# A change to a kernel

A Trainium2 kernel in raw Bass. Each change is traced through the code before it is run; then its result is given, and at the end why.

## The inputs

From the reference program:

~~~python
kernel_name = 'mk_decoder_postln_d1_seqx_r8_d43e91'
~~~

The reference program's inputs, by name, type and shape:

~~~text
x: float32 [8, 128, 256]
ctx_2048: float32 [8, 128, 256]
L0_attn_W: float32 [512, 256]
L0_attn_b: float32 [512]
L0_xattn_time_decay: float32 [256]
L0_xattn_time_first: float32 [256]
L0_ffn_W_up: float32 [1024, 256]
L0_ffn_b_up: float32 [1024]
L0_ffn_W_down: float32 [128, 1024]
L0_ffn_b_down: float32 [128]
L0_ffn_W_q: float32 [1024, 128]
L0_ffn_keys: float32 [8, 45, 2, 64]
L0_ffn_down_embed: float32 [2048, 128]
L0_ffn_up_embed: float32 [2048, 256]
~~~

## The kernel

This version passes the check below. Parts that the changes do not touch are left out, as marked.

~~~python
from contextlib import ExitStack
import concourse.bass as bass
from concourse import mybir
F32 = mybir.dt.float32
BF16 = mybir.dt.bfloat16
I32 = mybir.dt.int32
U32 = mybir.dt.uint32
ALU = mybir.AluOpType
ACT = mybir.ActivationFunctionType
AX_X = mybir.AxisListType.X
P = 128
def seq(which, *names):
    out = []
    for n in names:
        out.append((which, n) if isinstance(n, str) else (which, *n))
    return out
def rng(name, a, b):
    return [(name, i) for i in range(a, b)]
def gat(a, b):
    o = []
    for i in range(a, b):
        o += [("gather", i)]
        if i:
            o += [("gather_sum", i - 1)]
    if b == 8:
        o += [("gather_sum", 7)]
    return o
def spr(n):
    return [("rowT", n)] * (n >= 2) + [("wcols", n), ("spread", 2 * n), ("spread", 2 * n + 1)]
MIX_CHAIN = seq("m", "load", "attn", ("mean", 0), ("var", 0), "wkv1", "wkv2", "wkv3", ("mean", 1), ("var", 1),
          *rng("up", 0, 4), "down", "query", ("sim", 0), ("sim", 1), ("best", 0), ("best", 1))
MIX = MIX_CHAIN + seq("m", *rng("z", 0, 8), "choose", "rows")
EXP = seq("e", "slots", "keep", *rng("zrest", 0, 4), "col", ("rowT", 0), *rng("row", 0, 4), ("rowT", 1), *gat(0, 8), "weigh",
          *spr(0), *spr(1), *spr(2), *spr(3), ("outp", 0), ("outp", 1), ("out_stats", 0), ("out_stats", 1), ("out_norm", 0), ("out_norm", 1), "store")
BODY = (seq("m", "load", "attn") + seq("e", "slots", "keep", ("zrest", 0), ("zrest", 1), "col")
        + seq("m", ("mean", 0)) + seq("e", ("zrest", 2), ("zrest", 3), ("rowT", 0)) + seq("m", ("var", 0))
        + seq("e", ("rowT", 1)) + seq("m", "wkv1") + seq("e", *rng("row", 0, 4), *gat(0, 2)) + seq("m", "wkv2")
        + seq("e", *gat(2, 4)) + seq("m", "wkv3")+ seq("e", *gat(4, 6)) + seq("m", ("mean", 1)) + seq("e", *gat(6, 8))
        + seq("m", ("var", 1)) + seq("e", "weigh", ("wcols", 0), ("wcols", 1)) + seq("m", *rng("up", 0, 4))
# ... lines 40 to 42 left out
def decoder_kernel(nc, xT_in, ctxT_in, attn_WT, attn_b, time_decay, time_first, W_upT, b_up, W_downT, b_down,
                   W_qT, keys_T, down_embed_T, up_embed, out, a_scratch):
    D, TOK = xT_in.shape
    T = out.shape[1]
    KC = D // P
    PAR = 2
    GT = PAR * T
    GROUPS = TOK // GT
    SEQ = KC * PAR
    CROSS = W_upT.shape[1]
    CC = CROSS // P
    QC = W_qT.shape[1] // P
    HH, DK, PH, NK = keys_T.shape
    HEADS = QC
    HALVES = 2
    K8 = 8
    SLOTS = HEADS * K8
    NB = 16
    NROW = P
    BANKP = 16
    NBANK = T // BANKP
    NQ = 4
    QP = T // NQ
    EPS = 1e-5
    NEG = -1e38
    half_rows = (slice(0, SLOTS), slice(SLOTS, 2 * SLOTS))
    assert 2 * SLOTS == P and PAR * NB * BANKP == 512 and D == 256
    with ExitStack() as ctx:
        def sb(name, shape, dt):
            return ctx.enter_context(nc.sbuf_tensor(name, shape, dt))
        def sem(name):
            return ctx.enter_context(nc.semaphore(name))
        wa = sb("wa", [P, KC, 2 * D], F32)
        ba = sb("ba", [P, 2 * KC], F32)
        ba_half = sb("ba_half", [P, 2 * KC], F32)
        decay = sb("decay", [P, KC], F32)
        first = sb("first", [P, KC], F32)
        w_neg = sb("w_neg", [P, KC], F32)
        wup = sb("wup", [P, KC, CROSS], F32)
        bup = sb("bup", [P, CC], F32)
        bup_half = sb("bup_half", [P, CC], F32)
        wdn = sb("wdn", [P, CC, P], F32)
        bdn = sb("bdn", [P, 1], F32)
        wq = sb("wq", [P, QC * P], F32)
        keys = sb("keys", [P, PH, HH * NK], F32)
        deT = sb("deT", [P, NROW, NB], F32)
        ue = sb("ue", [P, NB, D], F32)
        ident = sb("ident", [P, P], F32)
        mean_w = sb("mean_w", [P, P], F32)
        row_id = sb("row_id", [P, 1], F32)
        iota_a = sb("iota_a", [P, NROW // 2, QP], BF16)
        iota8 = sb("iota8", [P, K8], F32)
        minus_half = sb("minus_half", [P, 1], F32)
        eps = sb("eps", [P, 1], F32)
        half = sb("half", [P, 1], F32)
        start_pat = sb("start_pat", [P, SEQ, T], F32)
        decay_pat = sb("decay_pat", [P, SEQ, T], F32)
        warm = sb("warm", [P, 1], F32)
        xT = sb("xT", [P, KC, GT], F32)
        vT = sb("vT", [P, KC, GT], F32)
        gates = sb("gates", [P, SEQ, T], F32)
# ... lines 104 to 106 left out
        W = KC * GT
        aa = sb("aa", [P, W + 1], F32)
# ... lines 109 to 113 left out
        eb = scr[:, 0:2 * W]
        ea = scr[:, 2 * W:4 * W]
        uk = scr[:, 4 * W:5 * W]
        q = scr[:, 5 * W:6 * W]
        kv = scr[:, 6 * W:7 * W]
        num = scr[:, 7 * W:8 * W]
# ... lines 120 to 122 left out
        bb = sb("bb", [P, W + 1], F32)
# ... lines 124 to 127 left out
        NS = PAR * SLOTS
# ... lines 129 to 149 left out
        Z = sb("Z", [P, NB, GT], F32)
        Zr = sb("Zr", [P, NB, GT], F32)
        A = Zr[:, :, :].rearrange("p b (r t) -> p r b t", r=PAR)
# ... lines 153 to 157 left out
        wcol = sb("wcol", [P, 2, 3, PAR * NB, QP], BF16)
# ... lines 159 to 165 left out
        Z_hi = Z[:, :, :].bitcast(BF16).rearrange("p b (t e) -> p b t e", e=2)
        Zr_hi = Zr[:, :, :].bitcast(BF16).rearrange("p b (t e) -> p b t e", e=2)
        bank = [ctx.enter_context(nc.psum_tensor(f"bank{i}", [P, 512], F32)) for i in range(8)]
        ps_pair = (bank[1], bank[2])
        ps_out = (bank[0], bank[1])
        ps_ring = (bank[3], bank[4], bank[6], bank[7])
        ps_ln = bank[5]
        s_x = sem("x_loaded")
        s_ctx = sem("ctx_loaded")
        s_w = [sem(f"weights_loaded{i}") for i in range(6)]
        s_const = sem("constants_ready")
        s_cst_pool = sem("pool_constants")
        s_neg = sem("decay_exp")
        s_params = sem("params_ready")
        s_gv = sem("gates_values_ready")
        s_setup = sem("decay_rate_ready")
# ... lines 182 to 185 left out
        s_cen = sem("centred_ready")
        s_sq = sem("squares_ready")
        s_var = sem("variance_ready")
        s_ve = sem("variance_eps_ready")
        s_rstd = sem("rstd_ready")
        s_ln = sem("ln_ready")
        s_pmax = sem("running_max_ready")
# ... lines 193 to 196 left out
        s_eb = sem("update_factors_ready")
        s_eax = sem("output_exponents_ready")
        s_ea = sem("output_factors_ready")
        s_up = sem("up_ready")
        s_act_h = sem("tanh_h_ready")
        s_h1 = sem("h1_ready")
        s_down = sem("down_ready")
# ... lines 204 to 218 left out
        s_zst = sem("z_stored")
        s_zr = sem("z_rest_ready")
# ... lines 221 to 230 left out
        s_out = sem("out_ready")
# ... lines 232 to 234 left out
        s_store = sem("out_stored")
        BASE, DMA_BASE = 1, 16
        primed = (s_keep, s_y, s_slotT, s_abpT, s_zst, s_g, s_a, s_ast, s_out, s_ob)
        def emit(eng, pieces, restart=None):
            def run(order, mix, exp):
                for which, name, *arg in order:
                    if name in pieces:
                        pieces[name](mix if which == "m" else exp, *arg)
                if restart:
                    restart()
            run(MIX, 0, None)
            with eng.Fori(0, GROUPS - 1) as g:
                run(BODY, g + 1, g)
            run(EXP, None, GROUPS - 1)
        block = ctx.enter_context(nc.Block())
        @block.sync
        def _(sp):
            sp.dma_start(wa[:, :, :], attn_WT.rearrange("(k p) d -> p k d", p=P)).then_inc(s_w[0], 16)
            sp.dma_start(ba[:, :], attn_b).then_inc(s_w[0], 16)
            sp.dma_start(decay[:, :], time_decay).then_inc(s_w[1], 16)
            sp.dma_start(first[:, :], time_first).then_inc(s_w[1], 16)
            sp.dma_start(bup[:, :], b_up).then_inc(s_w[1], 16)
            sp.dma_start(wup[:, :, :], W_upT.rearrange("(k p) d -> p k d", p=P)).then_inc(s_w[2], 16)
            sp.dma_start(wdn[:, :, :], W_downT.rearrange("(k p) d -> p k d", p=P)).then_inc(s_w[3], 16)
            sp.dma_start(bdn[:, :], b_down).then_inc(s_w[3], 16)
            sp.dma_start(wq[:, :], W_qT).then_inc(s_w[4], 16)
            sp.wait_ge(s_cst_pool, 2)
            for hh in range(HH):
                sp.dma_start(keys[hh * DK:(hh + 1) * DK, :, hh * NK:(hh + 1) * NK], keys_T[hh]).then_inc(s_w[4], 16)
            sp.dma_start(deT[:, :, :].rearrange("p a b -> p (a b)"), down_embed_T).then_inc(s_w[5], 16)
            sp.dma_start(ue[:, :, :].rearrange("p b d -> p (b d)"),
                         up_embed.rearrange("(a b) d -> a (b d)", b=NB)).then_inc(s_w[5], 16)
            def rows(g):
                sp.wait_ge(s_abp, g + 1)
                sp.dma_start(a_scratch[bass.ds(g, 1), :, :].rearrange("o t s -> t (o s)"), a16[:, :]).then_inc(s_scr, 16)
                sp.wait_ge(s_g, g * NBANK + BASE)
                sp.wait_ge(s_scr, g * 16 + 16)
                sp.dma_start(oh_row[:, :, :].rearrange("p t s -> p (t s)"),
                             a_scratch[bass.ds(g, 1), :, :].rearrange("o t s -> o (t s)").broadcast_to([P, T * P])
                             ).then_inc(s_ib, 16)
            def store(g):
                sp.wait_ge(s_ob, g * PAR + PAR + BASE)
                sp.dma_start(out.rearrange("(g r) t d -> g t r d", r=PAR)[bass.ds(g, 1)].rearrange("o t r d -> (o t) r d"),
                             ob[:, :, :]).then_inc(s_store, 16)
            emit(sp, dict(rows=rows, store=store))
            sp.wait_ge(s_store, 16 * GROUPS + DMA_BASE)
        @block.gpsimd
        def _(pool):
            for s in primed:
                pool.sem_inc(s, BASE)
            pool.sem_inc(s_store, DMA_BASE)
            nc.gpsimd.memset(keys[:, :, :], 0.0).then_inc(s_cst_pool, 1)
            nc.gpsimd.memset(ident[:, :], 0.0).then_inc(s_cst_pool, 1)
            nc.gpsimd.memset(minus_half[:, :], -0.5)
            nc.gpsimd.memset(eps[:, :], EPS)
            nc.gpsimd.memset(half[:, :], 0.5)
            nc.gpsimd.memset(mean_w[:, :], 1.0 / D)
            nc.gpsimd.memset(wcol[:, :, :, :, :], 0.0)
            nc.gpsimd.memset(pmax[:, 0:1], 0.0)
            nc.gpsimd.memset(aa[:, 0:1], 0.0)
            nc.gpsimd.memset(bb[:, 0:1], 0.0)
            nc.gpsimd.memset(gates[:, :, 0:1], 0.0)
            nc.gpsimd.memset(start_pat[:, :, :], 0.0).then_inc(s_cst_pool, 1)
            pool.wait_ge(s_cst_pool, 3)
            nc.gpsimd.memset(start_pat[:, :, 0:1], NEG)
            nc.gpsimd.iota(row_id[:, :], [[0, 1]], base=0, channel_multiplier=1, allow_small_or_imprecise_dtypes=True)
            nc.gpsimd.iota(iota8[:, :], [[1, K8]], base=0, channel_multiplier=0, allow_small_or_imprecise_dtypes=True)
            nc.gpsimd.iota(iota_a[:, :, :], [[1, NROW // 2], [0, QP]], base=0, channel_multiplier=0,
                           allow_small_or_imprecise_dtypes=True)
            nc.gpsimd.affine_select(out=ident[:, :], in_=ident[:, :], compare_op=ALU.not_equal, fill=1.0,
                                    base=0, pattern=[[-1, P]], channel_multiplier=1).then_inc(s_const, 1)
            def load(g):
                pool.wait_ge(s_y, g * 2 + BASE)
                cols = bass.ds(g * GT, GT)
                pool.dma_start(xT[:, :, :], xT_in.rearrange("(k p) t -> p k t", p=P)[:, :, cols]).then_inc(s_x, 16)
                pool.dma_start(vT[:, :, :], ctxT_in.rearrange("(k p) t -> p k t", p=P)[:, :, cols]).then_inc(s_ctx, 16)
            def wkv1(g):
                pool.wait_ge(s_pmax, g + 1)
                nc.gpsimd.tensor_tensor(pt[:, :], pmax[:, 0:W], start_pat[:, :, :].rearrange("p s t -> p (s t)"),
                                        ALU.add).then_inc(s_pt, 1)
            def zrest(g, n):
                c = slice(n * NB // NQ, (n + 1) * NB // NQ)
                pool.wait_ge(s_zr, g * NQ + n + 1)
                nc.gpsimd.tensor_tensor(Z_hi[:, c, :, 0], Zr[:, c, :], Zr_hi[:, c, :, 1],
                                        ALU.subtract).then_inc(s_zl, 1)
            emit(pool, dict(load=load, wkv1=wkv1, zrest=zrest))
        @block.scalar
        def _(act):
            act.wait_ge(s_w[1], 48)
            act.wait_ge(s_w[0], 32)
            nc.scalar.activation(w_neg[:, :], decay[:, :], ACT.Exp)
            nc.scalar.mul(ba_half[:, :], ba[:, :], 0.5)
            nc.scalar.mul(bup_half[:, :], bup[:, :], 0.5).then_inc(s_neg, 1)
            act.wait_ge(s_neg, 1)
            act.wait_ge(s_const, 1)
            act.wait_ge(s_w[3], 32)
            def attn(g):
                act.wait_ge(s_params, g * 2 + 1)
                for k in range(KC):
                    last = nc.scalar.activation(tanh_gv[:, k * GT:(k + 1) * GT], ps_ring[0][:, k * GT:(k + 1) * GT], ACT.Tanh,
                                                bias=ba_half[:, k:k + 1], scale=0.5)
                last.then_inc(s_tanh, 1)
                act.wait_ge(s_params, g * 2 + 2)
                for k in range(KC):
                    last = nc.scalar.activation(tanh_gv[:, W + k * GT:W + (k + 1) * GT],
                                                ps_ring[1][:, k * GT:(k + 1) * GT], ACT.Tanh,
                                                bias=ba[:, KC + k:KC + k + 1])
                act.wait_ge(s_tanh, g + 1)
                nc.scalar.activation(gates[:, :, 1:T], tanh_gv[:, 0:W].rearrange("p (s t) -> p s t", t=T)[:, :, 1:T],
                                     ACT.Identity, bias=half[:, 0:1], scale=0.5).then_inc(s_gv, 1)
            def mean(g, n):
                act.wait_ge(s_cen, g * 2 + n + 1)
                nc.scalar.activation(sq[:, :, :], (x1, x2)[n][:, :, :], ACT.Square).then_inc(s_sq, 1)
            def var(g, n):
                act.wait_ge(s_var, g * 2 + n + 1)
                nc.scalar.activation(rstd[:, :], ps_ln[:, GT:2 * GT], ACT.Sqrt, bias=eps[:, 0:1]).then_inc(s_rstd, 1)
            def wkv1(g):
                act.wait_ge(s_ln, g * 2 + 1)
                for c in range(KC):
                    last = nc.scalar.activation(uk[:, c * GT:(c + 1) * GT], x1[:, c, :], ACT.Identity,
                                                bias=first[:, c:c + 1])
                last.then_inc(s_uk, 1)
                act.wait_ge(s_ebx, g + 1)
                nc.scalar.activation(eb, eb, ACT.Exp).then_inc(s_eb, 1)
                act.wait_ge(s_eax, g + 1)
                nc.scalar.activation(ea, ea, ACT.Exp).then_inc(s_ea, 1)
            def keep(g):
                act.wait_ge(s_ln, g * 2 + 2)
                act.wait_ge(s_out, g * PAR + BASE)
                nc.scalar.copy(x2keep[:, :, :], x2[:, :, :]).then_inc(s_keep, 1)
            def up(g, j):
                act.wait_ge(s_up, g * (CC // 2) + j + 1)
                for c in (2 * j, 2 * j + 1):
                    ps = ps_ring[j][:, (c % 2) * GT:(c % 2 + 1) * GT]
                    nc.scalar.activation(hz[:, c, :], ps, ACT.Identity, bias=bup_half[:, c:c + 1], scale=0.5)
                    last = nc.scalar.activation(h1[:, c, :], ps, ACT.Tanh, bias=bup_half[:, c:c + 1], scale=0.5)
                last.then_inc(s_act_h, 1)
            def down(g):
                act.wait_ge(s_down, g + 1)
                nc.scalar.activation(hT[:, :], ps_ln[:, 0:GT], ACT.Identity, bias=bdn[:, 0:1]).then_inc(s_h, 1)
            def query(g):
                for j in range(QC // 2):
                    act.wait_ge(s_q, g * (QC // 2) + j + 1)
                    nc.scalar.copy(qT[:, 2 * j:2 * j + 2, :].rearrange("p c t -> p (c t)"),
                                   ps_ring[j][:, :]).then_inc(s_qT, 1)
            def z(g, n):
                act.wait_ge(s_z, g * NBANK + n + 1)
                if n == 0:
                    act.wait_ge(s_g, g * NBANK + BASE)
                nc.scalar.copy(Z[:, 2 * n:2 * n + 2, :].rearrange("p b t -> p (b t)"),
                               ps_ring[n % 4][:, :]).then_inc(s_zst, 1)
            def choose(g):
                act.wait_ge(s_top, g + 1)
                nc.scalar.activation(esc[:, :, :], esc[:, :, :], ACT.Exp).then_inc(s_esc, 1)
            def slots(g):
                act.wait_ge(s_abpT, g + 1 + BASE)
                nc.scalar.copy(aT[:, :], ps_ln[:, 0:T])
                nc.scalar.copy(bT[:, :], ps_ln[:, T:2 * T])
                nc.scalar.copy(pT[:, :], ps_ln[:, 2 * T:3 * T]).then_inc(s_slotT, 1)
            def weigh(g):
                act.wait_ge(s_m, g + 1)
                nc.scalar.activation(tw[:, :], zs[:, :], ACT.Tanh).then_inc(s_tw, 1)
            def spread(g, n):
                act.wait_ge(s_a, g * NBANK + n + 1 + BASE)
                nc.scalar.copy(A[:, :, :, n * BANKP:(n + 1) * BANKP].rearrange("p r b t -> p t r b"),
                               ps_pair[n % 2][:, :].rearrange("p (t r b) -> p t r b", t=BANKP, r=PAR)
                               ).then_inc(s_ast, 1)
            def out_stats(g, r):
                if r == PAR - 1:
                    act.wait_ge(s_vo, g * PAR + PAR)
                    nc.scalar.activation(vo[:, :], mv[:, :, 1], ACT.Sqrt, bias=eps[:, 0:1]).then_inc(s_ro, 1)
# ... lines 406 to 408 left out
        def _(dve):
            carriers = [0]
            def carry_wait():
                nc.vector.memset(spare[:, carriers[0]:carriers[0] + 1], 0.0)
                carriers[0] += 1
            def stepper(step_sem, per_group):
                count = [0]
                def step(g, ins, before_plain=False):
                    count[0] += 1
                    ins.then_inc(step_sem, 1)
                    dve.wait_ge(step_sem, g * per_group + count[0])
                    if before_plain:
                        carry_wait()
                def restart():
                    assert count[0] in (0, per_group), count[0]
                    count[0] = 0
                return step, restart
            mix_step, mix_restart = stepper(s_mix_step, 26)
            exp_step, exp_restart = stepper(s_exp_step, 9)
            def flat2(t):
                return t[:, :, :].rearrange("p k t -> p (k t)")
            def mean(g, n):
                dve.wait_ge(s_mean, g * 2 + n + 1)
                nc.vector.tensor_tensor((x1, x2)[n][:, :, :], y[:, :, :],
                                        ps_ln[:, 0:GT].unsqueeze(1).broadcast_to([P, KC, GT]),
                                        ALU.subtract).then_inc(s_cen, 1)
            def var(g, n):
                d = (x1, x2)[n]
                dve.wait_ge(s_cen, g * 2 + n + 1)
                dve.wait_ge(s_rstd, g * 2 + n + 1)
                mix_step(g, nc.vector.reciprocal(rstd[:, :], rstd[:, :]))
                nc.vector.tensor_tensor(d[:, :, :], d[:, :, :], rstd[:, :].unsqueeze(1).broadcast_to([P, KC, GT]),
                                        ALU.mult).then_inc(s_ln, 1)
            def attn(g):
                dve.wait_ge(s_gv, g + 1)
                mix_step(g, nc.vector.tensor_tensor_scan(flat2(y), gates[:, :, :].rearrange("p s t -> p (s t)"),
                                                         tanh_gv[:, W:2 * W], 0.0, ALU.mult, ALU.add))
                nc.vector.tensor_tensor(y[:, :, :], y[:, :, :], xT[:, :, :], ALU.add).then_inc(s_y, 1)
            k = flat2(x1)
            def wkv1(g):
                dve.wait_ge(s_ln, g * 2 + 1)
                nc.vector.tensor_tensor_scan(pmax[:, 1:W + 1], decay_pat[:, :, :].rearrange("p s t -> p (s t)"),
                                             k, 0.0, ALU.add, ALU.max).then_inc(s_pmax, 1)
                dve.wait_ge(s_pmax, g + 1)
                nc.vector.tensor_tensor(eb[:, W:2 * W], k, pmax[:, 1:W + 1], ALU.subtract)
                dve.wait_ge(s_pt, g + 1)
                for c in range(KC):
                    last = nc.vector.scalar_tensor_tensor(
                        eb[:, c * GT:(c + 1) * GT], pt[:, c * GT:(c + 1) * GT], w_neg[:, c:c + 1],
                        pmax[:, 1 + c * GT:1 + (c + 1) * GT], ALU.add, ALU.subtract)
                last.then_inc(s_ebx, 1)
                dve.wait_ge(s_ebx, g + 1)
                dve.wait_ge(s_uk, g + 1)
                mix_step(g, nc.vector.tensor_tensor(q, pt[:, :], uk, ALU.max))
                nc.vector.tensor_tensor(ea[:, 0:W], pt[:, :], q, ALU.subtract)
                nc.vector.tensor_tensor(ea[:, W:2 * W], uk, q, ALU.subtract).then_inc(s_eax, 1)
            def wkv2(g):
                dve.wait_ge(s_eb, g + 1)
                dve.wait_ge(s_ctx, g * 16 + 16)
                mix_step(g, nc.vector.tensor_tensor(kv, eb[:, W:2 * W], flat2(vT), ALU.mult))
                dve.wait_ge(s_keep, g + BASE)
                nc.vector.tensor_tensor_scan(aa[:, 1:W + 1], eb[:, 0:W], kv, 0.0, ALU.mult, ALU.add)
                nc.vector.tensor_tensor_scan(bb[:, 1:W + 1], eb[:, 0:W], eb[:, W:2 * W], 0.0, ALU.mult, ALU.add)
            def wkv3(g):
                dve.wait_ge(s_ea, g + 1)
                mix_step(g, nc.vector.tensor_tensor(num, ea[:, W:2 * W], flat2(vT), ALU.mult))
                nc.vector.tensor_tensor(uk, ea[:, 0:W], aa[:, 0:W], ALU.mult)
                mix_step(g, nc.vector.tensor_tensor(den, ea[:, 0:W], bb[:, 0:W], ALU.mult))
                nc.vector.tensor_tensor(num, num, uk, ALU.add)
                mix_step(g, nc.vector.tensor_tensor(den, den, ea[:, W:2 * W], ALU.add))
                mix_step(g, nc.vector.reciprocal(den, den))
                mix_step(g, nc.vector.tensor_tensor(num, num, den, ALU.mult))
                nc.vector.tensor_tensor(flat2(y), num, k, ALU.add).then_inc(s_y, 1)
            def up(g, j):
                dve.wait_ge(s_act_h, g * (CC // 2) + j + 1)
                c = slice(2 * j, 2 * j + 2)
                nc.vector.scalar_tensor_tensor(h1[:, c, :], h1[:, c, :], 1.0, hz[:, c, :],
                                               ALU.add, ALU.mult).then_inc(s_h1, 1)
            def halves_best(g, r):
                dve.wait_ge(s_sim, g * PAR + r + 1)
# ... lines 489 to 500 left out
            def choose(g):
# ... lines 502 to 540 left out
                nc.vector.tensor_tensor(abp[:, 2, :].rearrange("p (s k) -> p s k", k=K8), esc[:, :, :],
                                        esum[:, :].unsqueeze(2).broadcast_to([P, PAR * HEADS, K8]),
                                        ALU.mult).then_inc(s_abp, 1)
            def rowT(g, n):
                dve.wait_ge(s_a, g * NBANK + max(n - 1, 0) * 2 + BASE)
                for hf, src in ((0, aT), (1, aT_hi)):
                    last = nc.vector.tensor_tensor(
                        oh_rowT[:, n % 2, hf * NROW // 2:(hf + 1) * NROW // 2, :],
                        src[:, n * QP:(n + 1) * QP].unsqueeze(1).broadcast_to([P, NROW // 2, QP]),
                        iota_a[:, :, :], ALU.is_equal)
                last.then_inc(s_ohrT, 1)
            def col(g):
                dve.wait_ge(s_slotT, g + 1 + BASE)
                dve.wait_ge(s_a, g * NBANK + BASE)
                nc.vector.tensor_scalar(aT_hi[:, :], aT[:, :], -float(NROW // 2), None, ALU.add)
                for n in range(NQ):
                    last = nc.vector.tensor_tensor(
                        oh_col[:, :, n * QP:(n + 1) * QP],
                        bT[:, n * QP:(n + 1) * QP].unsqueeze(1).broadcast_to([P, NB, QP]),
                        iota_a[:, 0:NB, :], ALU.is_equal)
                exp_step(g, last)
            def zrest(g, n):
                if n == 0:
                    dve.wait_ge(s_out, g * PAR + BASE)
                c = slice(n * NB // NQ, (n + 1) * NB // NQ)
                dve.wait_ge(s_zst, g * NBANK + 2 * n + 2 + BASE)
                nc.vector.tensor_tensor(Zr[:, c, :], Z[:, c, :], Z_hi[:, c, :, 1], ALU.subtract).then_inc(s_zr, 1)
            def row(g, n):
                dve.wait_ge(s_ib, g * 16 + 16)
                o = oh_row[:, n * QP:(n + 1) * QP, :]
                nc.vector.tensor_scalar(o, o, row_id[:, 0:1], None, ALU.is_equal).then_inc(s_ohr, 1)
            def gather(g, n):
                dve.wait_ge(s_g, g * NBANK + n + 1 + BASE)
                if n >= 2:
                    dve.wait_ge(s_gsum, g * NBANK + n - 1)
                ps = ps_pair[n % 2][:, :].rearrange("p (t r b) -> p t r b", t=BANKP, r=PAR)
                for r, rows in enumerate(half_rows):
                    last = nc.vector.tensor_tensor(
                        zsel[rows, n % 2, :, :], ps[rows, :, r, :],
                        oh_col[rows, :, n * BANKP:(n + 1) * BANKP].rearrange("p b t -> p t b"), ALU.mult)
                last.then_inc(s_gused, 1)
            def gather_sum(g, n):
                dve.wait_ge(s_gused, g * NBANK + n + 1)
                nc.vector.tensor_reduce(zs[:, n * BANKP:(n + 1) * BANKP], zsel[:, n % 2, :, :], AX_X,
                                        ALU.add).then_inc(s_gsum, 1)
            def weigh(g):
                dve.wait_ge(s_gsum, g * NBANK + NBANK)
                nc.vector.scalar_tensor_tensor(zs[:, :], zs[:, :], 0.5, pT[:, :], ALU.mult, ALU.mult).then_inc(s_m, 1)
                dve.wait_ge(s_tw, g + 1)
                exp_step(g, nc.vector.scalar_tensor_tensor(wr[:, 0, :], tw[:, :], 1.0, zs[:, :], ALU.add, ALU.mult))
                exp_step(g, nc.vector.tensor_copy(w3[:, 0, :], wr[:, 0, :]))
                exp_step(g, nc.vector.tensor_tensor(wr[:, 1, :], wr[:, 0, :], w3[:, 0, :], ALU.subtract))
                exp_step(g, nc.vector.tensor_copy(w3[:, 1, :], wr[:, 1, :]))
                exp_step(g, nc.vector.tensor_tensor(w3[:, 2, :], wr[:, 1, :], w3[:, 1, :], ALU.subtract))
# ... lines 595 to 603 left out
            def out_stats(g, r):
                dve.wait_ge(s_out, g * PAR + r + 1 + BASE)
                exp_step(g, nc.vector.bn_stats(stats[:, r, :], ps_out[r][:, 0:D]), True)
                nc.vector.bn_aggr(mv[:, r, :], stats[:, r, :]).then_inc(s_vo, 1)
            def out_norm(g, r):
                if r == 0:
                    dve.wait_ge(s_ro, g + 1)
                    exp_step(g, nc.vector.reciprocal(vo[:, :], vo[:, :]))
                dve.wait_ge(s_store, g * 16 + DMA_BASE)
                nc.vector.tensor_scalar(ob[:, r, :], ps_out[r][:, 0:D], mv[:, r, 0:1], vo[:, r:r + 1],
                                        ALU.subtract, ALU.mult).then_inc(s_ob, 1)
            dve.wait_ge(s_const, 1)
            dve.wait_ge(s_neg, 1)
            nc.vector.tensor_scalar(w_neg[:, :], w_neg[:, :], -1.0, None, ALU.mult).then_inc(s_setup, 1)
            dve.wait_ge(s_setup, 1)
            for c in range(KC):
                sl = slice(c * PAR, (c + 1) * PAR)
                nc.vector.tensor_scalar(decay_pat[:, sl, :], start_pat[:, sl, :], w_neg[:, c:c + 1], None, ALU.add)
            def restart():
                mix_restart()
                exp_restart()
            emit(dve, dict(attn=attn, mean=mean, var=var, wkv1=wkv1, wkv2=wkv2, wkv3=wkv3, up=up, best=halves_best,
                           choose=choose, rowT=rowT, col=col, zrest=zrest, row=row, gather=gather,
                           gather_sum=gather_sum, weigh=weigh, wcols=wcols, out_stats=out_stats, out_norm=out_norm), restart)
        @block.tensor
        def _(pe):
            def mm(out_, lhsT, rhs, start, stop):
                return nc.tensor.matmul(out_, lhsT, rhs, start=start, stop=stop)
            pe.wait_ge(s_const, 1)
            pe.wait_ge(s_w[0], 32)
            pe.wait_ge(s_w[2], 16)
            pe.wait_ge(s_w[3], 32)
            pe.wait_ge(s_w[4], 48)
            pe.wait_ge(s_w[5], 32)
            def attn(g):
                pe.wait_ge(s_x, g * 16 + 16)
                pe.wait_ge(s_zst, g * NBANK + BASE)
                for d in range(2 * KC):
                    for k in range(KC):
                        last = mm(ps_ring[d // KC][:, (d % KC) * GT:(d % KC + 1) * GT],
                                  wa[:, k, d * P:(d + 1) * P], xT[:, k, :], k == 0, k == KC - 1)
                    if d % KC == KC - 1:
                        last.then_inc(s_params, 1)
            def mean(g, n):
                pe.wait_ge(s_slotT, g + BASE)
                pe.wait_ge(s_y, g * 2 + n + 1 + BASE)
                for k in range(KC):
                    last = mm(ps_ln[:, 0:GT], mean_w[:, :], y[:, k, :], k == 0, k == KC - 1)
                last.then_inc(s_mean, 1)
            def var(g, n):
                pe.wait_ge(s_sq, g * 2 + n + 1)
                for k in range(KC):
                    last = mm(ps_ln[:, GT:2 * GT], mean_w[:, :], sq[:, k, :], k == 0, k == KC - 1)
                last.then_inc(s_var, 1)
            def up(g, j):
                pe.wait_ge(s_ln, g * 2 + 2)
                for c in (2 * j, 2 * j + 1):
                    for k in range(KC):
                        last = mm(ps_ring[j][:, (c % 2) * GT:(c % 2 + 1) * GT],
                                  wup[:, k, c * P:(c + 1) * P], x2[:, k, :], k == 0, k == KC - 1)
                last.then_inc(s_up, 1)
            def down(g):
                for c in range(CC):
                    if c % 2 == 0:
                        pe.wait_ge(s_h1, g * (CC // 2) + c // 2 + 1)
                    last = mm(ps_ln[:, 0:GT], wdn[:, c, :], h1[:, c, :], c == 0, c == CC - 1)
                last.then_inc(s_down, 1)
            def query(g):
                pe.wait_ge(s_h, g + 1)
                for c in range(QC):
                    last = mm(ps_ring[c // 2][:, (c % 2) * GT:(c % 2 + 1) * GT],
                              wq[:, c * P:(c + 1) * P], hT[:, :], True, True)
                    if c % 2:
                        last.then_inc(s_q, 1)
            def sim(g, r):
                pe.wait_ge(s_qT, g * (QC // 2) + QC // 2)
                for c in range(QC):
                    hf, hp = c // (QC // 2), c % (QC // 2)
                    last = mm(ps_ring[2 * r + hf][:, hp * HH * NK:(hp + 1) * HH * NK],
                              qT[:, c, r * T:(r + 1) * T], keys[:, c, :], True, True)
                last.then_inc(s_sim, 1)
            def z(g, n):
                if n == 0:
                    pe.wait_ge(s_simused, g * PAR + PAR)
                if n >= 4:
                    pe.wait_ge(s_zst, g * NBANK + n - 3 + BASE)
                for j in range(2):
                    last = mm(ps_ring[n % 4][:, j * GT:(j + 1) * GT], deT[:, :, 2 * n + j], hT[:, :], True, True)
                last.then_inc(s_z, 1)
            def slots(g):
                pe.wait_ge(s_abp, g + 1)
                for i in range(3):
                    last = nc.tensor.transpose(ps_ln[:, i * T:(i + 1) * T], abp[:, i, :], ident[:, :])
                last.then_inc(s_abpT, 1)
            def gather(g, n):
                if n == 0:
                    pe.wait_ge(s_zl, g * NQ + NQ)
                    pe.wait_ge(s_ast, g * NBANK + BASE)
                    pe.wait_ge(s_ob, g * PAR + BASE)
# ... lines 703 to 741 left out
def kernel(x, ctx_2048, L0_attn_W, L0_attn_b, L0_xattn_time_decay, L0_xattn_time_first, L0_ffn_W_up, L0_ffn_b_up,
# ... lines 743 to 746 left out
    def lay(a):
        return np.ascontiguousarray(a)
    def cols(a):
        a = np.asarray(a)
        return lay(a.reshape(-1, P).T)
    x, ctx_2048 = np.asarray(x), np.asarray(ctx_2048)
    B, T, D = x.shape
# ... lines 754 to 772 left out
    args = [nc.dram_tensor(name, a.shape, mybir.dt.from_np(a.dtype), kind="ExternalInput").ap()
            for name, a in arrays.items()]
    out = nc.dram_tensor("out", (B, T, D), F32, kind="ExternalOutput").ap()
    a_scratch = nc.dram_tensor("a_scratch", (B // 2, T, P), BF16, kind="Internal").ap()
# ... lines 777 to 779 left out
~~~

## The check

Each version is built for the chip and then run in the instruction-level simulator with its race detector on. The run must end, and the outputs must be finite and agree with the reference within bounds. A version can fail by a data race, a semaphore race, a deadlock, NaN or inf, wrong values, a read of memory that it has not written, or a refusal by the build. The simulator fills memory that was never written with NaN and refuses most reads of bytes that still belong to an earlier tile.

## Change 1, to the kernel above

~~~diff
--- before.py
+++ after.py
@@ -32,8 +32,8 @@
 MIX = MIX_CHAIN + seq("m", *rng("z", 0, 8), "choose", "rows")
 EXP = seq("e", "slots", "keep", *rng("zrest", 0, 4), "col", ("rowT", 0), *rng("row", 0, 4), ("rowT", 1), *gat(0, 8), "weigh",
           *spr(0), *spr(1), *spr(2), *spr(3), ("outp", 0), ("outp", 1), ("out_stats", 0), ("out_stats", 1), ("out_norm", 0), ("out_norm", 1), "store")
-BODY = (seq("m", "load", "attn") + seq("e", "slots", "keep", ("zrest", 0), ("zrest", 1), "col")
-        + seq("m", ("mean", 0)) + seq("e", ("zrest", 2), ("zrest", 3), ("rowT", 0)) + seq("m", ("var", 0))
+BODY = (seq("m", "load") + seq("e", *rng("zrest", 0, 4)) + seq("m", "attn") + seq("e", "slots", "keep", "col")
+        + seq("m", ("mean", 0)) + seq("e", ("rowT", 0)) + seq("m", ("var", 0))
         + seq("e", ("rowT", 1)) + seq("m", "wkv1") + seq("e", *rng("row", 0, 4), *gat(0, 2)) + seq("m", "wkv2")
         + seq("e", *gat(2, 4)) + seq("m", "wkv3")+ seq("e", *gat(4, 6)) + seq("m", ("mean", 1)) + seq("e", *gat(6, 8))
         + seq("m", ("var", 1)) + seq("e", "weigh", ("wcols", 0), ("wcols", 1)) + seq("m", *rng("up", 0, 4))
@@ -92,12 +92,10 @@
         row_id = sb("row_id", [P, 1], F32)
         iota_a = sb("iota_a", [P, NROW // 2, QP], BF16)
         iota8 = sb("iota8", [P, K8], F32)
-        minus_half = sb("minus_half", [P, 1], F32)
         eps = sb("eps", [P, 1], F32)
         half = sb("half", [P, 1], F32)
         start_pat = sb("start_pat", [P, SEQ, T], F32)
         decay_pat = sb("decay_pat", [P, SEQ, T], F32)
-        warm = sb("warm", [P, 1], F32)
         xT = sb("xT", [P, KC, GT], F32)
         vT = sb("vT", [P, KC, GT], F32)
         gates = sb("gates", [P, SEQ, T], F32)
@@ -170,11 +168,21 @@
         ps_out = (bank[0], bank[1])
         ps_ring = (bank[3], bank[4], bank[6], bank[7])
         ps_ln = bank[5]
+        s_x_first = sem("x_of_first_group_loaded")
+        s_ctx_first = sem("ctx_of_first_group_loaded")
         s_x = sem("x_loaded")
         s_ctx = sem("ctx_loaded")
-        s_w = [sem(f"weights_loaded{i}") for i in range(6)]
-        s_const = sem("constants_ready")
-        s_cst_pool = sem("pool_constants")
+        s_bias = sem("biases_loaded")
+        s_w_attn = sem("attention_weights_loaded")
+        s_w_up = sem("up_weights_loaded")
+        s_w_down = sem("down_weights_loaded")
+        s_w_query = sem("query_weights_loaded")
+        s_w_down_embed = sem("down_embed_loaded")
+        s_w_up_embed = sem("up_embed_loaded")
+        s_const = sem("small_constants_ready")
+        s_pat = sem("start_pattern_step")
+        s_zeros = sem("zeros_ready")
+        s_tables = sem("tables_ready")
         s_neg = sem("decay_exp")
         s_params = sem("params_ready")
         s_gv = sem("gates_values_ready")
@@ -186,7 +194,6 @@
         s_cen = sem("centred_ready")
         s_sq = sem("squares_ready")
         s_var = sem("variance_ready")
-        s_ve = sem("variance_eps_ready")
         s_rstd = sem("rstd_ready")
         s_ln = sem("ln_ready")
         s_pmax = sem("running_max_ready")
@@ -197,6 +204,8 @@
         s_eb = sem("update_factors_ready")
         s_eax = sem("output_exponents_ready")
         s_ea = sem("output_factors_ready")
+        s_aa = sem("value_sums_ready")
+        s_num = sem("numerator_step")
         s_up = sem("up_ready")
         s_act_h = sem("tanh_h_ready")
         s_h1 = sem("h1_ready")
@@ -235,6 +244,8 @@
         s_store = sem("out_stored")
         BASE, DMA_BASE = 1, 16
         primed = (s_keep, s_y, s_slotT, s_abpT, s_zst, s_g, s_a, s_ast, s_out, s_ob)
+        def first_group(g):
+            return isinstance(g, int) and g == 0
         def emit(eng, pieces, restart=None):
             def run(order, mix, exp):
                 for which, name, *arg in order:
@@ -246,24 +257,25 @@
             with eng.Fori(0, GROUPS - 1) as g:
                 run(BODY, g + 1, g)
             run(EXP, None, GROUPS - 1)
+        def load_inputs(eng, g, s_x, s_ctx):
+            cols = bass.ds(g * GT, GT)
+            eng.dma_start(xT[:, :, :], xT_in.rearrange("(k p) t -> p k t", p=P)[:, :, cols]).then_inc(s_x, 16)
+            eng.dma_start(vT[:, :, :], ctxT_in.rearrange("(k p) t -> p k t", p=P)[:, :, cols]).then_inc(s_ctx, 16)
         block = ctx.enter_context(nc.Block())
         @block.sync
         def _(sp):
-            sp.dma_start(wa[:, :, :], attn_WT.rearrange("(k p) d -> p k d", p=P)).then_inc(s_w[0], 16)
-            sp.dma_start(ba[:, :], attn_b).then_inc(s_w[0], 16)
-            sp.dma_start(decay[:, :], time_decay).then_inc(s_w[1], 16)
-            sp.dma_start(first[:, :], time_first).then_inc(s_w[1], 16)
-            sp.dma_start(bup[:, :], b_up).then_inc(s_w[1], 16)
-            sp.dma_start(wup[:, :, :], W_upT.rearrange("(k p) d -> p k d", p=P)).then_inc(s_w[2], 16)
-            sp.dma_start(wdn[:, :, :], W_downT.rearrange("(k p) d -> p k d", p=P)).then_inc(s_w[3], 16)
-            sp.dma_start(bdn[:, :], b_down).then_inc(s_w[3], 16)
-            sp.dma_start(wq[:, :], W_qT).then_inc(s_w[4], 16)
-            sp.wait_ge(s_cst_pool, 2)
+            load_inputs(sp, 0, s_x_first, s_ctx_first)
+            sp.dma_start(wa[:, :, :], attn_WT.rearrange("(k p) d -> p k d", p=P)).then_inc(s_w_attn, 16)
+            sp.dma_start(wup[:, :, :], W_upT.rearrange("(k p) d -> p k d", p=P)).then_inc(s_w_up, 16)
+            sp.dma_start(wdn[:, :, :], W_downT.rearrange("(k p) d -> p k d", p=P)).then_inc(s_w_down, 16)
+            sp.dma_start(bdn[:, :], b_down).then_inc(s_w_down, 16)
+            sp.dma_start(wq[:, :], W_qT).then_inc(s_w_query, 16)
+            sp.wait_ge(s_zeros, 1)
             for hh in range(HH):
-                sp.dma_start(keys[hh * DK:(hh + 1) * DK, :, hh * NK:(hh + 1) * NK], keys_T[hh]).then_inc(s_w[4], 16)
-            sp.dma_start(deT[:, :, :].rearrange("p a b -> p (a b)"), down_embed_T).then_inc(s_w[5], 16)
+                sp.dma_start(keys[hh * DK:(hh + 1) * DK, :, hh * NK:(hh + 1) * NK], keys_T[hh]).then_inc(s_w_query, 16)
+            sp.dma_start(deT[:, :, :].rearrange("p a b -> p (a b)"), down_embed_T).then_inc(s_w_down_embed, 16)
             sp.dma_start(ue[:, :, :].rearrange("p b d -> p (b d)"),
-                         up_embed.rearrange("(a b) d -> a (b d)", b=NB)).then_inc(s_w[5], 16)
+                         up_embed.rearrange("(a b) d -> a (b d)", b=NB)).then_inc(s_w_up_embed, 16)
             def rows(g):
                 sp.wait_ge(s_abp, g + 1)
                 sp.dma_start(a_scratch[bass.ds(g, 1), :, :].rearrange("o t s -> t (o s)"), a16[:, :]).then_inc(s_scr, 16)
@@ -283,51 +295,68 @@
             for s in primed:
                 pool.sem_inc(s, BASE)
             pool.sem_inc(s_store, DMA_BASE)
-            nc.gpsimd.memset(keys[:, :, :], 0.0).then_inc(s_cst_pool, 1)
-            nc.gpsimd.memset(ident[:, :], 0.0).then_inc(s_cst_pool, 1)
-            nc.gpsimd.memset(minus_half[:, :], -0.5)
+            nc.gpsimd.memset(half[:, :], 0.5)
             nc.gpsimd.memset(eps[:, :], EPS)
-            nc.gpsimd.memset(half[:, :], 0.5)
-            nc.gpsimd.memset(mean_w[:, :], 1.0 / D)
-            nc.gpsimd.memset(wcol[:, :, :, :, :], 0.0)
+            nc.gpsimd.memset(gates[:, :, 0:1], 0.0)
+            nc.gpsimd.memset(mean_w[:, :], 1.0 / D).then_inc(s_const, 1)
+            nc.gpsimd.memset(start_pat[:, :, :], 0.0).then_inc(s_pat, 1)
+            nc.gpsimd.memset(keys[:, :, :], 0.0).then_inc(s_zeros, 1)
+            pool.wait_ge(s_pat, 1)
             nc.gpsimd.memset(pmax[:, 0:1], 0.0)
             nc.gpsimd.memset(aa[:, 0:1], 0.0)
             nc.gpsimd.memset(bb[:, 0:1], 0.0)
-            nc.gpsimd.memset(gates[:, :, 0:1], 0.0)
-            nc.gpsimd.memset(start_pat[:, :, :], 0.0).then_inc(s_cst_pool, 1)
-            pool.wait_ge(s_cst_pool, 3)
-            nc.gpsimd.memset(start_pat[:, :, 0:1], NEG)
+            nc.gpsimd.memset(start_pat[:, :, 0:1], NEG).then_inc(s_pat, 1)
+            nc.gpsimd.memset(ident[:, :], 0.0).then_inc(s_zeros, 1)
             nc.gpsimd.iota(row_id[:, :], [[0, 1]], base=0, channel_multiplier=1, allow_small_or_imprecise_dtypes=True)
             nc.gpsimd.iota(iota8[:, :], [[1, K8]], base=0, channel_multiplier=0, allow_small_or_imprecise_dtypes=True)
             nc.gpsimd.iota(iota_a[:, :, :], [[1, NROW // 2], [0, QP]], base=0, channel_multiplier=0,
                            allow_small_or_imprecise_dtypes=True)
+            pool.wait_ge(s_zeros, 2)
             nc.gpsimd.affine_select(out=ident[:, :], in_=ident[:, :], compare_op=ALU.not_equal, fill=1.0,
-                                    base=0, pattern=[[-1, P]], channel_multiplier=1).then_inc(s_const, 1)
+                                    base=0, pattern=[[-1, P]], channel_multiplier=1).then_inc(s_tables, 1)
+            nc.gpsimd.memset(wcol[:, :, :, :, :], 0.0).then_inc(s_tables, 1)
             def load(g):
+                if first_group(g):
+                    return
                 pool.wait_ge(s_y, g * 2 + BASE)
-                cols = bass.ds(g * GT, GT)
-                pool.dma_start(xT[:, :, :], xT_in.rearrange("(k p) t -> p k t", p=P)[:, :, cols]).then_inc(s_x, 16)
-                pool.dma_start(vT[:, :, :], ctxT_in.rearrange("(k p) t -> p k t", p=P)[:, :, cols]).then_inc(s_ctx, 16)
+                load_inputs(pool, g, s_x, s_ctx)
             def wkv1(g):
                 pool.wait_ge(s_pmax, g + 1)
                 nc.gpsimd.tensor_tensor(pt[:, :], pmax[:, 0:W], start_pat[:, :, :].rearrange("p s t -> p (s t)"),
                                         ALU.add).then_inc(s_pt, 1)
+            def wkv3(g):
+                pool.wait_ge(s_ea, g + 1)
+                if first_group(g):
+                    pool.wait_ge(s_ctx_first, 16)
+                else:
+                    pool.wait_ge(s_ctx, g * 16)
+                nc.gpsimd.tensor_tensor(num, ea[:, W:2 * W], vT[:, :, :].rearrange("p k t -> p (k t)"), ALU.mult)
+                pool.wait_ge(s_aa, g + 1)
+                nc.gpsimd.tensor_tensor(uk, ea[:, 0:W], aa[:, 0:W], ALU.mult).then_inc(s_num, 1)
+                pool.wait_ge(s_num, g * 2 + 1)
+                nc.gpsimd.tensor_tensor(num, num, uk, ALU.add).then_inc(s_num, 1)
             def zrest(g, n):
+                if n == 0:
+                    pool.wait_ge(s_out, g * PAR + BASE)
                 c = slice(n * NB // NQ, (n + 1) * NB // NQ)
+                pool.wait_ge(s_zst, g * NBANK + 2 * n + 2 + BASE)
+                nc.gpsimd.tensor_tensor(Zr[:, c, :], Z[:, c, :], Z_hi[:, c, :, 1], ALU.subtract).then_inc(s_zr, 1)
                 pool.wait_ge(s_zr, g * NQ + n + 1)
                 nc.gpsimd.tensor_tensor(Z_hi[:, c, :, 0], Zr[:, c, :], Zr_hi[:, c, :, 1],
                                         ALU.subtract).then_inc(s_zl, 1)
-            emit(pool, dict(load=load, wkv1=wkv1, zrest=zrest))
+            emit(pool, dict(load=load, wkv1=wkv1, wkv3=wkv3, zrest=zrest))
         @block.scalar
         def _(act):
-            act.wait_ge(s_w[1], 48)
-            act.wait_ge(s_w[0], 32)
+            act.dma_start(ba[:, :], attn_b).then_inc(s_bias, 16)
+            act.dma_start(decay[:, :], time_decay).then_inc(s_bias, 16)
+            act.dma_start(first[:, :], time_first).then_inc(s_bias, 16)
+            act.dma_start(bup[:, :], b_up).then_inc(s_bias, 16)
+            act.wait_ge(s_bias, 64)
             nc.scalar.activation(w_neg[:, :], decay[:, :], ACT.Exp)
             nc.scalar.mul(ba_half[:, :], ba[:, :], 0.5)
             nc.scalar.mul(bup_half[:, :], bup[:, :], 0.5).then_inc(s_neg, 1)
             act.wait_ge(s_neg, 1)
             act.wait_ge(s_const, 1)
-            act.wait_ge(s_w[3], 32)
             def attn(g):
                 act.wait_ge(s_params, g * 2 + 1)
                 for k in range(KC):
@@ -370,6 +399,8 @@
                     last = nc.scalar.activation(h1[:, c, :], ps, ACT.Tanh, bias=bup_half[:, c:c + 1], scale=0.5)
                 last.then_inc(s_act_h, 1)
             def down(g):
+                if first_group(g):
+                    act.wait_ge(s_w_down, 32)
                 act.wait_ge(s_down, g + 1)
                 nc.scalar.activation(hT[:, :], ps_ln[:, 0:GT], ACT.Identity, bias=bdn[:, 0:1]).then_inc(s_h, 1)
             def query(g):
@@ -439,7 +470,19 @@
                 mix_step(g, nc.vector.reciprocal(rstd[:, :], rstd[:, :]))
                 nc.vector.tensor_tensor(d[:, :, :], d[:, :, :], rstd[:, :].unsqueeze(1).broadcast_to([P, KC, GT]),
                                         ALU.mult).then_inc(s_ln, 1)
+            def patterns():
+                dve.wait_ge(s_neg, 1)
+                nc.vector.tensor_scalar(w_neg[:, :], w_neg[:, :], -1.0, None, ALU.mult).then_inc(s_setup, 1)
+                dve.wait_ge(s_setup, 1)
+                dve.wait_ge(s_pat, 2)
+                for c in range(KC):
+                    sl = slice(c * PAR, (c + 1) * PAR)
+                    last = nc.vector.tensor_scalar(decay_pat[:, sl, :], start_pat[:, sl, :], w_neg[:, c:c + 1], None, ALU.add)
+                last.then_inc(s_setup, 1)
+                dve.wait_ge(s_setup, 2)
             def attn(g):
+                if first_group(g):
+                    patterns()
                 dve.wait_ge(s_gv, g + 1)
                 mix_step(g, nc.vector.tensor_tensor_scan(flat2(y), gates[:, :, :].rearrange("p s t -> p (s t)"),
                                                          tanh_gv[:, W:2 * W], 0.0, ALU.mult, ALU.add))
@@ -464,19 +507,21 @@
                 nc.vector.tensor_tensor(ea[:, W:2 * W], uk, q, ALU.subtract).then_inc(s_eax, 1)
             def wkv2(g):
                 dve.wait_ge(s_eb, g + 1)
-                dve.wait_ge(s_ctx, g * 16 + 16)
+                if first_group(g):
+                    dve.wait_ge(s_ctx_first, 16)
+                else:
+                    dve.wait_ge(s_ctx, g * 16)
                 mix_step(g, nc.vector.tensor_tensor(kv, eb[:, W:2 * W], flat2(vT), ALU.mult))
                 dve.wait_ge(s_keep, g + BASE)
-                nc.vector.tensor_tensor_scan(aa[:, 1:W + 1], eb[:, 0:W], kv, 0.0, ALU.mult, ALU.add)
-                nc.vector.tensor_tensor_scan(bb[:, 1:W + 1], eb[:, 0:W], eb[:, W:2 * W], 0.0, ALU.mult, ALU.add)
+                nc.vector.tensor_tensor_scan(aa[:, 1:W + 1], eb[:, 0:W], kv, 0.0, ALU.mult, ALU.add).then_inc(s_aa, 1)
+                mix_step(g, nc.vector.tensor_tensor_scan(bb[:, 1:W + 1], eb[:, 0:W], eb[:, W:2 * W], 0.0,
+                                                         ALU.mult, ALU.add))
             def wkv3(g):
                 dve.wait_ge(s_ea, g + 1)
-                mix_step(g, nc.vector.tensor_tensor(num, ea[:, W:2 * W], flat2(vT), ALU.mult))
-                nc.vector.tensor_tensor(uk, ea[:, 0:W], aa[:, 0:W], ALU.mult)
                 mix_step(g, nc.vector.tensor_tensor(den, ea[:, 0:W], bb[:, 0:W], ALU.mult))
-                nc.vector.tensor_tensor(num, num, uk, ALU.add)
                 mix_step(g, nc.vector.tensor_tensor(den, den, ea[:, W:2 * W], ALU.add))
                 mix_step(g, nc.vector.reciprocal(den, den))
+                dve.wait_ge(s_num, g * 2 + 2)
                 mix_step(g, nc.vector.tensor_tensor(num, num, den, ALU.mult))
                 nc.vector.tensor_tensor(flat2(y), num, k, ALU.add).then_inc(s_y, 1)
             def up(g, j):
@@ -550,6 +595,7 @@
                         iota_a[:, :, :], ALU.is_equal)
                 last.then_inc(s_ohrT, 1)
             def col(g):
+                dve.wait_ge(s_tables, 2)
                 dve.wait_ge(s_slotT, g + 1 + BASE)
                 dve.wait_ge(s_a, g * NBANK + BASE)
                 nc.vector.tensor_scalar(aT_hi[:, :], aT[:, :], -float(NROW // 2), None, ALU.add)
@@ -559,12 +605,6 @@
                         bT[:, n * QP:(n + 1) * QP].unsqueeze(1).broadcast_to([P, NB, QP]),
                         iota_a[:, 0:NB, :], ALU.is_equal)
                 exp_step(g, last)
-            def zrest(g, n):
-                if n == 0:
-                    dve.wait_ge(s_out, g * PAR + BASE)
-                c = slice(n * NB // NQ, (n + 1) * NB // NQ)
-                dve.wait_ge(s_zst, g * NBANK + 2 * n + 2 + BASE)
-                nc.vector.tensor_tensor(Zr[:, c, :], Z[:, c, :], Z_hi[:, c, :, 1], ALU.subtract).then_inc(s_zr, 1)
             def row(g, n):
                 dve.wait_ge(s_ib, g * 16 + 16)
                 o = oh_row[:, n * QP:(n + 1) * QP, :]
@@ -612,31 +652,22 @@
                 dve.wait_ge(s_store, g * 16 + DMA_BASE)
                 nc.vector.tensor_scalar(ob[:, r, :], ps_out[r][:, 0:D], mv[:, r, 0:1], vo[:, r:r + 1],
                                         ALU.subtract, ALU.mult).then_inc(s_ob, 1)
-            dve.wait_ge(s_const, 1)
-            dve.wait_ge(s_neg, 1)
-            nc.vector.tensor_scalar(w_neg[:, :], w_neg[:, :], -1.0, None, ALU.mult).then_inc(s_setup, 1)
-            dve.wait_ge(s_setup, 1)
-            for c in range(KC):
-                sl = slice(c * PAR, (c + 1) * PAR)
-                nc.vector.tensor_scalar(decay_pat[:, sl, :], start_pat[:, sl, :], w_neg[:, c:c + 1], None, ALU.add)
             def restart():
                 mix_restart()
                 exp_restart()
             emit(dve, dict(attn=attn, mean=mean, var=var, wkv1=wkv1, wkv2=wkv2, wkv3=wkv3, up=up, best=halves_best,
-                           choose=choose, rowT=rowT, col=col, zrest=zrest, row=row, gather=gather,
+                           choose=choose, rowT=rowT, col=col, row=row, gather=gather,
                            gather_sum=gather_sum, weigh=weigh, wcols=wcols, out_stats=out_stats, out_norm=out_norm), restart)
         @block.tensor
         def _(pe):
             def mm(out_, lhsT, rhs, start, stop):
                 return nc.tensor.matmul(out_, lhsT, rhs, start=start, stop=stop)
-            pe.wait_ge(s_const, 1)
-            pe.wait_ge(s_w[0], 32)
-            pe.wait_ge(s_w[2], 16)
-            pe.wait_ge(s_w[3], 32)
-            pe.wait_ge(s_w[4], 48)
-            pe.wait_ge(s_w[5], 32)
             def attn(g):
-                pe.wait_ge(s_x, g * 16 + 16)
+                if first_group(g):
+                    pe.wait_ge(s_w_attn, 16)
+                    pe.wait_ge(s_x_first, 16)
+                else:
+                    pe.wait_ge(s_x, g * 16)
                 pe.wait_ge(s_zst, g * NBANK + BASE)
                 for d in range(2 * KC):
                     for k in range(KC):
@@ -645,6 +676,8 @@
                     if d % KC == KC - 1:
                         last.then_inc(s_params, 1)
             def mean(g, n):
+                if first_group(g):
+                    pe.wait_ge(s_const, 1)
                 pe.wait_ge(s_slotT, g + BASE)
                 pe.wait_ge(s_y, g * 2 + n + 1 + BASE)
                 for k in range(KC):
@@ -656,6 +689,8 @@
                     last = mm(ps_ln[:, GT:2 * GT], mean_w[:, :], sq[:, k, :], k == 0, k == KC - 1)
                 last.then_inc(s_var, 1)
             def up(g, j):
+                if first_group(g):
+                    pe.wait_ge(s_w_up, 16)
                 pe.wait_ge(s_ln, g * 2 + 2)
                 for c in (2 * j, 2 * j + 1):
                     for k in range(KC):
@@ -663,12 +698,16 @@
                                   wup[:, k, c * P:(c + 1) * P], x2[:, k, :], k == 0, k == KC - 1)
                 last.then_inc(s_up, 1)
             def down(g):
+                if first_group(g):
+                    pe.wait_ge(s_w_down, 32)
                 for c in range(CC):
                     if c % 2 == 0:
                         pe.wait_ge(s_h1, g * (CC // 2) + c // 2 + 1)
                     last = mm(ps_ln[:, 0:GT], wdn[:, c, :], h1[:, c, :], c == 0, c == CC - 1)
                 last.then_inc(s_down, 1)
             def query(g):
+                if first_group(g):
+                    pe.wait_ge(s_w_query, 48)
                 pe.wait_ge(s_h, g + 1)
                 for c in range(QC):
                     last = mm(ps_ring[c // 2][:, (c % 2) * GT:(c % 2 + 1) * GT],
@@ -683,6 +722,10 @@
                               qT[:, c, r * T:(r + 1) * T], keys[:, c, :], True, True)
                 last.then_inc(s_sim, 1)
             def z(g, n):
+                if first_group(g):
+                    pe.wait_ge(s_w_down_embed, 16)
+                    pe.wait_ge(s_w_up_embed, 16)
+                    pe.wait_ge(s_tables, 1)
                 if n == 0:
                     pe.wait_ge(s_simused, g * PAR + PAR)
                 if n >= 4:
~~~

### Trace

1. The hunks, in order.
 - `BODY`: all four `zrest` move before `attn`. `EXP` is unchanged.
 - Buffers `minus_half` and `warm` go. Semaphore `s_ve` goes. `s_w[0..5]` becomes seven named semaphores, `s_cst_pool` splits into `s_pat` and `s_zeros`, and `s_tables` is new. New: `s_x_first`, `s_ctx_first`, `s_aa`, `s_num`.
 - `first_group` and `load_inputs` are added. Group 0 of `xT`/`vT` is loaded on sync, and four bias loads move to scalar.
 - Gpsimd: constants are reordered, `load(0)` returns early, `wkv3` is new (`num`, `uk`), and `zrest` does both subtractions.
 - Scalar: `s_w_down` is waited for in `down`.
 - Vector: `patterns()` moves into `attn`, `wkv2`/`wkv3` are recut, `col` waits for `s_tables`, and `zrest` goes.
 - Tensor: the start waits move into the first use in group 0.

2. Step counts. `mix_step` must total 26 per group. Old `wkv2` had 1 and old `wkv3` had 5 (num, den, den, reciprocal, num). New `wkv2` has 2 (kv, bb scan) and new `wkv3` has 4 (den, den, reciprocal, num). Both sums are 6, so 26 holds. `zrest` never used `exp_step`, so 9 holds too.

3. Group indexing. `first_group` is true only for the Python int 0. MIX passes int 0; the loop passes `g + 1`, a register expression. For mix group 1 the wait is `s_x >= 16`, and load(1) is the first to add 16 to `s_x`. Group 2 waits for 32, after load(2). The same holds for `s_ctx` in vector `wkv2` and gpsimd `wkv3`. The last mix group is GROUPS-1, with GROUPS-1 loads issued, so the counts match.

4. Does load(1) overwrite `xT`/`vT` while group 0 is in use? It waits for `s_y >= 3`: one primed, one from vector `attn`, one from the end of `wkv3`. Tensor reads `xT` before `s_params`, then `s_gv`, then `s_y`. The new gpsimd read of `vT` precedes `s_num` = 2, which vector awaits through `dve.wait_ge(s_num, g * 2 + 2)` before its second `s_y`. The sync DMAs had landed before those readers ran. Ordered.

5. Weights. `wa`: `s_w_attn` 16. `wup`: 16. `wdn` and `bdn`: `s_w_down` 32, awaited by tensor and scalar. `wq` plus two key DMAs: 48, the total the old code used. `deT` and `ue`: 16 each, before `z`. The biases give 4 x 16 = 64, awaited before the first `activation`. Every wait is for the full total.

6. Can `s_zeros >= 1` be met by the ident memset rather than the keys memset? Both are gpsimd increments in program order, keys first. Each core runs its share in order, and completion needs all eight. The key DMAs therefore follow the keys memset. `s_tables >= 1` is met by `affine_select` first, and `>= 2` needs the `wcol` memset as well.

7. Constants needed early. `half`, `eps`, gates column 0 and `mean_w` precede the `s_const` increment. Scalar awaits it before `attn`, tensor in `mean(0, n)`. Vector's scan of `gates` waits for `s_gv`, which scalar gives after `s_const`. Column 0 of `pmax`, `aa`, `bb` and the `NEG` column precede `s_pat` = 2, awaited in `patterns()`. There `w_neg` is read after `s_setup` 1 and `decay_pat` after `s_setup` 2. Gpsimd reads `start_pat` in `wkv1` after `s_pmax`, hence after `s_pat` 2.

8. Vector lost its opening `s_const` wait, which used to cover `iota8`, `iota_a`, `row_id` and `wcol`. `choose(0)` runs before the first `col`, and its body is partly left out; is a read of `iota8` there unordered? Gpsimd issues the iotas and the `wcol` memset before `wkv1(0)`, whose add increments `s_pt`. Vector runs `dve.wait_ge(s_pt, g + 1)` in `wkv1(0)`, before `best` and `choose`. That orders every table. `ident` is covered on tensor by `s_tables` 1 in `z`, ahead of `slots`.

9. Gpsimd `wkv3`, group 0. `s_ea >= 1` puts the `num` write after scalar's exponent of `ea`, which follows vector's reads of `uk` and `q` through `s_eax`. `num = ea*vT` is issued. `s_aa >= 1` precedes the read of `aa` and the write of `uk`. `s_num` goes to 1, is awaited, and the add raises it to 2. Vector meanwhile touches `den`, `ea`, `bb`; two engines reading `ea` do not conflict. The old code kept `den` apart from `num` and `uk`, all live together. In mix group 1 the waits are 3 and 4; in group k they are 2k+1 and 2k+2. All operands are fp32 SBUF, legal on gpsimd.

10. Could `den` be a view of `ea[:, 0:W]`, or `num` share bytes with something used by the gathers in between? The definitions at lines 109-113, 120-122 and 124-127 are left out, and nothing printed shows such sharing. The verdict does not rest on it.

11. The removed `num` step used to fence the `aa`/`bb` scans before `den`. The new `mix_step` around the `bb` scan waits for it, so the read of `bb` is not stale. The vector page's warning on same-engine read-after-write is met. `num*den` follows the reciprocal step and `s_num`.

12. Reuse in the next group. Scalar writes `uk` after `s_ln`, vector writes `ea` and `aa` later still, and all follow vector's wait for `s_num` 2 in the previous group. `keep` still guards `aa`.

13. `zrest` on gpsimd. For g=0, n=0: `s_out >= 1` (primed), `s_zst >= 3`, `s_zr` to 1, awaited, then the low halves and `s_zl`. For n=3: `s_zst >= 9`. For g=1: `s_out >= 3`, the two `s_out` increments of group 0, so `A`, which shares `Zr`, has been read. Scalar's next Z copy waits for `s_g`, behind tensor's `s_zl` wait. The mixed fp32/bf16 subtract has the operand types of the gpsimd one already present.

14. Waits that left vector with `zrest`: `s_out` is already met by `out_stats` of the previous group (r=1 waits for the same 2g+1). `s_zst` in full reaches vector through tensor `attn`, `s_params` and `s_gv`.

15. Cycles? Gpsimd in BODY runs load(g+1), zrest(g), wkv1(g+1), wkv3(g+1). The first two need only the previous iteration's work. `wkv1` needs `s_pmax`, which vector gives before its gathers. `wkv3` needs `s_aa`, behind gathers 0 and 1, which need `s_zl`, already given. No cycle appears.

16. Names `minus_half`, `warm`, `s_ve` and `s_w` have no remaining printed use. Parts of choose, gather, halves_best, kernel, outp, spread and wcols are left out.

17. Weighing: no printed line leaves an access unordered or a count unmet. The riskiest new access is gpsimd writing `num` and `uk` beside vector; `dve.wait_ge(s_num, g * 2 + 2)` closes it, with `s_ea` and `s_aa` in front. The remaining doubt is a hidden alias in the scratch buffer. The forecast is a pass.

Verdict before the run: it passes the check (chance of passing: 83 in 100).

### Result

The version passed the check.

## Why change 1 passed

A near version failed with a data race:

~~~text
RaceCondition: Single-core race (core 0)
READ(vT) without proper synchronization with prior op WRITE(vT) that updates ctx_loaded to 16, but this READ only waited on ctx_loaded >= 0. The prior op is SDMA packets on SWDGE queue 0 (qPoolDynamic) engines 0,1,2,3,4,5,6,7,8,9,10,11,12,13,14,15 (#1 on engine 0).
Prior Instruction I-168 :  PL DMACopy out=[dt.float32@vT_set:[[512, 128], [256, 2], [1, 256]], R64[Pool_bcreg0_lo:Pool_bcreg0_hi]] in=[dt.float32@ctxT_in_set:R[Pool_tmp_165][[1024, 128], [131072, 2], [1, 256]], R64[Pool_bcreg0_lo:Pool_bcreg0_hi]] queue=qPoolDynamic mode=Copy oob_is_err=True cce_op=AluOpType.bypass single_packet=False ant_dge_precooked=False  update:S[ctx_loaded]+=16
[cut]
~~~

From that version to this one:

~~~diff
--- before.py
+++ after.py
@@ -327,4 +327,8 @@
             def wkv3(g):
                 pool.wait_ge(s_ea, g + 1)
+                if first_group(g):
+                    pool.wait_ge(s_ctx_first, 16)
+                else:
+                    pool.wait_ge(s_ctx, g * 16)
                 nc.gpsimd.tensor_tensor(num, ea[:, W:2 * W], vT[:, :, :].rearrange("p k t -> p (k t)"), ALU.mult)
                 pool.wait_ge(s_aa, g + 1)
~~~

The new Pool `wkv3` is a second reader of `vT`, and a DMA fills `vT`. Vector's `wkv2` has its own wait, but it orders only Vector. Pool's first multiply comes before `pool.wait_ge(s_aa, g + 1)`, so nothing from `wkv2` reaches it in time. `s_ea` comes from Vector's exponents and Scalar's `Exp`, and in the loop nothing before them waits for that group's `s_ctx` count. Issuing the DMA from the Pool queue does not help either: the Trainium skill's DMA page says data has landed only when the full increment has arrived.

Two lines keep it right: `pool.wait_ge(s_ctx_first, 16)` for group 0, and `pool.wait_ge(s_ctx, g * 16)` afterwards, which is 16 for group 1.

The near version lacks exactly these. Its message names I-168, the Pool-queue write of `vT` that takes `ctx_loaded` to 16, and a read that waited only for `ctx_loaded >= 0`. The reader is cut off; it is likely Pool's `num` multiply in the loop's first trip, mix group 1. In group 0 the near version lacks the wait for the sync-queue load too; no message shows a race there. The rule comes from the message and the DMA page: every engine that reads the loaded bytes needs an order after the full count, unless something else already shows it that the load is complete.

On a chip. No chip run of this version is shown, and a pass in the simulator leaves that open.

The trace in hindsight. The forecast was right. Steps 3 and 4 come nearest to the deciding place: step 3 counts the `s_ctx` waits for Vector and for Pool `wkv3`, and step 4 covers the overwrite of `vT`. Neither asks whether Pool needs its own wait. Step 9 walks through Pool `wkv3` without the `s_ctx_first` wait, and step 17 ranks the `num`/`uk` writes as riskiest, although the near version broke on the `vT` read. The counts hold on recounting: 26 mix steps kept by 2 + 4, `s_y` at 3, `s_zst` at 9, `s_num` at 2k+2. Steps 10 and 16 leave scratch aliases and hidden bodies open; the pass settles them for the simulator only.

To carry over. When work moves to another engine, list each DMA-filled operand it reads and find, on that engine and before the read, a wait that follows the load's full count; the old engine's wait does not carry over unless a semaphore passes it on.
